# A change to a kernel

A Trainium2 kernel in raw Bass. Each change is traced through the code before it is run; then its result is given, and at the end why.

## The inputs

From the reference program:

~~~python
kernel_name = 'mk_hybrid_d1_jaxref_r4_de6e15'
~~~

The reference program's inputs, by name, type and shape:

~~~text
L0_attn_a_x: float32 [8, 512, 256]
L0_attn_a_ln1_g: float32 [256]
L0_attn_a_ln1_b: float32 [256]
L0_attn_a_ln2_g: float32 [256]
L0_attn_a_ln2_b: float32 [256]
L0_attn_a_rms_w: float32 [256]
L0_attn_a_in_proj_w: float32 [256, 512]
L0_attn_a_conv_w: float32 [256, 4]
L0_attn_a_conv_b: float32 [256]
L0_attn_a_x_proj_w: float32 [256, 96]
L0_attn_a_dt_proj_w: float32 [64, 256]
L0_attn_a_dt_proj_b: float32 [256]
L0_attn_a_A_log: float32 [256, 16]
L0_attn_a_D_param: float32 [256]
L0_attn_a_out_proj_w: float32 [256, 256]
L0_attn_a_ffn_w1: float32 [256, 1024]
L0_attn_a_ffn_b1: float32 [1024]
L0_attn_a_ffn_w2: float32 [1024, 256]
L0_attn_a_ffn_b2: float32 [256]
L0_attn_b_w_att_val: float32 [16, 16, 16]
L0_attn_b_wv_w: float32 [256, 256]
L0_attn_b_wv_b: float32 [256]
L0_attn_b_out_w: float32 [256, 256]
L0_attn_b_out_b: float32 [256]
L0_ffn_wf: float32 [256, 256]
L0_ffn_uf: float32 [256, 256]
L0_ffn_bf: float32 [256]
L0_ffn_wi: float32 [256, 256]
L0_ffn_ui: float32 [256, 256]
L0_ffn_bi: float32 [256]
L0_ffn_wc: float32 [256, 256]
L0_ffn_uc: float32 [256, 256]
L0_ffn_bc: float32 [256]
L0_ffn_wo: float32 [256, 256]
L0_ffn_uo: float32 [256, 256]
L0_ffn_bo: float32 [256]
L0_ffn_in_c: float32 [256]
~~~

## The kernel

This version passes the check below. Parts that the changes do not touch are left out, as marked.

~~~python
import numpy as np
import concourse.bass as bass
from concourse import mybir
from contextlib import ExitStack
F32 = mybir.dt.float32
BF16 = mybir.dt.bfloat16
ALU = mybir.AluOpType
ACT = mybir.ActivationFunctionType
AXIS = mybir.AxisListType
P = 128
D = 256
NB, L = 8, 512
NT = L // P
NF = D // P
NS = 16
SG = 4
# ... lines 17 to 22 left out
NH, HD = 16, 16
HU = NH // 2
# ... lines 25 to 38 left out
NU = 2 * NB
NSC = HU * NT
# ... lines 41 to 43 left out
    def up(self, ins, by=1):
        ins.then_inc(self.sem, by)
        self.n += by
def first_uses():
    place, who = {}, []
    def use(engine, name, b, count):
        for k in range(count):
            place[name, b, k] = len(who)
            who.append(engine)
    for i in range(-2, NB + 2):
        mid, front, back, gate = (0 <= i + d < NB for d in (1, 2, -1, -2))
# ... lines 55 to 74 left out
        if gate:
            use("dve", "gc", i - 2, 2)
        if back:
            use("dve", "ffn_out", i - 1, 2)
        if gate:
            use("dve", "gf", i - 2, 2)
        if front:
            use("act", "fturn", i + 2, 2)
    return place, who
def second_uses():
    place, who = {}, []
    def use(name, engine):
        place[name] = len(who)
# ... lines 88 to 122 stand in the diff
    use(("on", u), "act")
    use(("o", last, 0), "dve")
    use(("o", last, 1), "dve")
    use(("gturn", last, 0), "act")
    use(("gturn", last, 1), "act")
    use(("gf", last, 1), "act")
    use(("xwo", last, 0), "dve")
    use(("xwo", last, 1), "dve")
    return place, who
def build(nc, t_in, out):
    ctx = ExitStack()
    with ctx:
        sem = lambda name: ctx.enter_context(nc.semaphore(name))
        psum = ctx.enter_context(nc.psum_tensor("psum", [P, 8, L], F32))
        bank = lambda i: psum[:, i, :]
        halves = lambda v: v.rearrange("p (u d) -> p u d", u=2)
        kn = lambda ap: ap.rearrange("(k p) n -> p k n", p=P)
        rows_of = lambda ap: ap.rearrange("t p d -> p t d")
        dram = lambda name, shape, dt: nc.dram_tensor(name, shape, dt, kind="Internal").ap()
# ... lines 142 to 146 left out
        x1_dram, x3_dram = (dram(f"x_after_{n}", (NB, NT, P, D), F32) for n in ("mamba", "attention"))
        xwo1_dram, xwo2_dram = (dram(f"xwo_{n}", (NB, NT, P, D), F32) for n in ("first", "second"))
# ... lines 149 to 157 left out
        tok = lambda v: v.rearrange("p (t d) -> p t d", t=NT)
        feat = lambda v: v.rearrange("p (f t) -> p f t", f=NF)
# ... lines 160 to 175 left out
        over_tiles = lambda r: r.unsqueeze(1).to_broadcast([P, NT, D])
# ... lines 177 to 188 left out
        x_front, xi_pad = sb1("x_front", NT, D), sb1("xi_pad", NF, TAPS - 1 + L)
        sz = [sb1(f"sz{i}", NF, L) for i in range(2)]
        dbc, dd_out = sb1("dbc", L), sb1("dd_out", NF, 2, L)
        NSLOT = 6
        ddb = [sb1(f"ddb{i}", 2, L) for i in range(NSLOT)]
        bcb = [sb1(f"bcb{i}", 2, 2, L) for i in range(2)]
        dA = [psum[:, 2 * i:2 * i + 2, :] for i in range(2)]
        NHB = 8
        hb = [sb1(f"hb{i}", 2, L) for i in range(NHB)]
        T0, T1 = (sb1(f"front{i}", NT * D) for i in range(2))
        mid0, mid1 = (sb1(f"middle{i}", NT * D) for i in range(2))
# ... lines 200 to 206 stand in the diff
        mx = [sb2(f"mx{i}", NSC) for i in range(2)]
        nm, nm_parts = sb2("nm", P), sb2("nm_parts", 3, P, dt=BF16)
        rden = sb2("rden", NT, HU)
# ... lines 210 to 220 stand in the diff
        att = ExitStack()
        sb3 = lambda name, *shape, dt=F32: place(att, name, *shape, dt=dt)
        qp = [sb3(f"qp{i}", HU, L, dt=BF16) for i in range(3)]
        kp = [sb3(f"kp{i}", HU, L, dt=BF16) for i in range(3)]
        parts = [sb3(f"parts_sb{i}", 3, NF, L, dt=BF16) for i in range(2)]
        v_sb = [sb3(f"v_sb{i}", NT, NH, VW) for i in range(2)]
        att.close()
        out_x = [place(third, f"out_x{i}", NT, D) for i in range(NB - 1)]
        out_xwo = [place(third, f"out_xwo{i}", NT, D) for i in range(NB - 1)]
# ... lines 230 to 249 left out
        c2_init, x2_in, xwo_in = sem("c2_init"), [sem(f"x2_in{i}") for i in range(2)], [sem(f"xwo_in{i}") for i in range(2)]
        xc2_ok, th2_ok, x2_ok, a_var, a_rstd, xa_ok, x2b_ok = (sem(n) for n in ("xc2_ok", "th2_ok", "x2_ok", "a_var", "a_rstd", "xa_ok", "x2b_ok"))
        m2_pe, m2_act, m2_dve, cast_ok, sub_ok, v_ok = (sem(n) for n in ("m2_pe", "m2_act", "m2_dve", "cast_ok", "sub_ok", "v_ok"))
# ... lines 253 to 256 left out
        g_var, g_rstd, xr2_ok, p2_ok, c2_new = (sem(n) for n in ("g_var", "g_rstd", "xr2_ok", "p2_ok", "c2_new"))
        x3_sent, xwo2_sent = [sem(f"x3_sent{i}") for i in range(2)], [sem(f"xwo2_sent{i}") for i in range(2)]
# ... lines 259 to 284 left out
        def sp_first(e):
# ... lines 286 to 302 left out
            def bc_load(b, q):
# ... lines 304 to 306 left out
                src = bc_dram[b % 2].rearrange("(c s q g) t -> s q c (g t)", c=2, s=SG, q=2)
                for c in range(2):
                    e.dma_start(bcb[q][:, c].rearrange("p g t -> p (g t)"),
                                src[:, q, c].unsqueeze(0).to_broadcast([EB, SG, 2 * L])).then_inc(bc_in[q], 16)
            def dd_load(b, j):
# ... lines 312 to 318 left out
                e.dma_start(ddb[n % NSLOT], dd_dram[b % 2][j * EB:(j + 1) * EB].unsqueeze(1)
                            .to_broadcast([EB, SG, 2, L])).then_inc(dd_in[n % NSLOT], 16)
            for i in range(-2, NB + 2):
                s, mid, front, back, gate = (0 <= i + d < NB for d in (0, 1, 2, -1, -2))
# ... lines 323 to 333 left out
                if gate:
                    ring_out(e, "xwo", i - 2, 1)
                    e.dma_start(rows_of(xwo1_dram[i - 2]), tok(G2)).then_inc(xwo1_sent[(i - 2) % 2], 16)
# ... lines 337 to 346 left out
                if s:
# ... lines 348 to 351 left out
                    e.dma_start(xh_back, rows_of(xh_dram[i % 4])).then_inc(xh_back_in, 16)
# ... lines 353 to 367 left out
                if front:
# ... lines 369 to 372 left out
                    e.dma_start(rows_of(xh_dram[b % 4]), x_front).then_inc(xh_sent[b % 4], 16)
# ... lines 374 to 378 left out
                if back:
                    ring_out(e, "ffn_out", i - 1, 1)
                    e.dma_start(rows_of(x1_dram[i - 1]), x_back).then_inc(x1_sent[(i - 1) % 2], 16)
        def dve_first(e, own):
# ... lines 383 to 405 left out
            def first_front():
# ... lines 407 to 409 left out
                e.tensor_tensor(tok(T0), tok(T0), over_tiles(row("ln1_b")), ALU.add).then_inc(h_ok, 1)
                e.wait_ge(h_ok, 1)
                e.wait_ge(xn_ok, 1)
                e.tensor_tensor(x_front, x_front, tok(T0), ALU.add).then_inc(xh_ok, 1)
            def norm_moments(src, which, var):
                moments(src, bg_stats[which], bg_mv[which]).then_inc(var, 1)
# ... lines 416 to 462 left out
                own.up(e.scalar_tensor_tensor(bank(4), x, col("D", f), bank(4), ALU.mult, ALU.add))
# ... lines 464 to 466 left out
            def back_sum(b):
                e.wait_ge(xh_back_in, 16 * (b + 1))
                for u in range(2):
                    tiles = slice(2 * u, 2 * u + 2)
                    ring_done(e, "out", b, u)
                    e.tensor_tensor(xh_back[:, tiles, :], halves(ring("out", b, u)), xh_back[:, tiles, :], ALU.add).then_inc(r_dve, 1)
# ... lines 473 to 477 left out
            def back_new(b):
                e.wait_ge(xs_ok, b + 1)
                for u in range(2):
                    tiles = slice(2 * u, 2 * u + 2)
                    ring_done(e, "ffn_out", b, u)
                    e.tensor_tensor(x_back[:, tiles, :], halves(ring("ffn_out", b, u)), x_back[:, tiles, :], ALU.add).then_inc(r_dve, 1)
# ... lines 484 to 487 left out
            def gate_in(b):
                ring_out(e, "gi", b, 1)
                for f in range(NF):
                    e.wait_ge(gth_ok, 4 * b + f + 1)
                    e.scalar_tensor_tensor(feat(X1)[:, f, :], feat(X1)[:, f, :], 1.0, ring("gc", b, f), ALU.add, ALU.mult).then_inc(r_dve, 1)
            def gate_state(b):
# ... lines 494 to 498 left out
                for f in range(NF):
                    e.wait_ge(gth_ok, 4 * b + 3 + f)
                    e.scalar_tensor_tensor(c_state[:, f, :], ring("gf", b, f), 1.0, c_state[:, f, :], ALU.add, ALU.mult).then_inc(r_dve, 1)
# ... lines 502 to 506 left out
            for i in range(-1, NB + 2):
                s, mid, front, back, gate = (0 <= i + d < NB for d in (0, 1, 2, -1, -2))
# ... lines 509 to 539 left out
        def act_first(e, own):
# ... lines 541 to 624 left out
            def apply(src, dst, which, done):
                for t in range(NT):
                    ins = e.activation(dst[:, t, :], src[:, t, :], ACT.Identity, scale=bg_rs[which][:, t:t + 1], bias=bg_nb[which][:, t:t + 1])
                ins.then_inc(done, 1)
# ... lines 629 to 647 left out
            def gate_turned(b):
                for f in range(NF):
                    ring_done(e, "gturn", b, f)
                    e.activation(feat(X0)[:, f, :], ring("gturn", b, f), ACT.Copy).then_inc(r_act, 1)
            def gate_xwo(b):
                for u in range(2):
                    ring_done(e, "xwo", b, u)
                    e.activation(tok(G2)[:, 2 * u:2 * u + 2, :], halves(ring("xwo", b, u)), ACT.Copy).then_inc(r_act, 1)
            def gate_i(b):
                for f in range(NF):
                    ring_done(e, "gi", b, f)
                    e.activation(feat(X1)[:, f, :], ring("gi", b, f), ACT.Tanh, bias=half_bias[:, 2 + f:3 + f], scale=0.5).then_inc(r_act, 1)
            def gate_c(b):
                for f in range(NF):
                    ring_done(e, "gc", b, f)
                    e.activation(ring("gc", b, f), ring("gc", b, f), ACT.Tanh, bias=col("bc", f), scale=1.0).then_inc(gth_ok, 1)
            def gate_f(b):
                for f in range(NF):
                    ring_done(e, "gf", b, f)
                    e.activation(ring("gf", b, f), ring("gf", b, f), ACT.Tanh, bias=half_bias[:, f:f + 1], scale=0.5).then_inc(gth_ok, 1)
            for i in range(-2, NB + 2):
                s, mid, front, back, gate = (0 <= i + d < NB for d in (0, 1, 2, -1, -2))
# ... lines 670 to 728 left out
        def pool_first(e, own):
# ... lines 730 to 760 left out
            def front_scale(b):
# ... lines 762 to 764 left out
                e.tensor_tensor(tok(T0), tok(T0), over_tiles(row("ln1_b")), ALU.add).then_inc(h_ok, 1)
            def front_sum(b):
                e.wait_ge(h_ok, b + 1)
                e.wait_ge(xn_ok, b + 1)
                e.tensor_tensor(x_front, x_front, tok(T0), ALU.add).then_inc(xh_ok, 1)
# ... lines 770 to 796 left out
            for i in range(-2, NB + 2):
                s, mid, front, back, gate = (0 <= i + d < NB for d in (0, 1, 2, -1, -2))
# ... lines 799 to 830 left out
        def pe_first(e):
            e.wait_ge(w_small, 64)
            def turn(src, f, to):
# ... lines 834 to 844 left out
            def turned(name, b, src):
                for f in range(NF):
                    ring_free(e, name, b, f)
                    turn(tok(src), f, ring(name, b, f)).then_inc(r_pe, 1)
            def front(b):
# ... lines 850 to 902 left out
            def gate_turn(b):
                e.wait_ge(xr_ok, b + 1)
                turned("gturn", b, G0)
            def gate_xwo(b):
                if b == 0:
                    e.wait_ge(w_gate, 64)
                ring_out(e, "gturn", b, 1)
                for u in range(2):
                    ring_free(e, "xwo", b, u)
                    token_product(ring("xwo", b, u), u, feat(X0), wo).then_inc(r_pe, 1)
# ... lines 913 to 965 left out
        PLACE, WHO = second_uses()
        LAST_BANKS = (0, 1, 5, 6, 7)
        misc = lambda name: bank(2 + PLACE[name] % 3)
        def misc_done(e, name):
            e.wait_ge(m2_pe, PLACE[name] + 1)
        def misc_out(e, name):
            k = PLACE[name]
            if WHO[k] == "act":
                e.wait_ge(m2_act, WHO[:k + 1].count("act"))
            else:
                e.wait_ge(m2_dve, WHO[:k + 1].count("dve"))
# ... lines 977 to 983 left out
        def scores_at(p, s):
            u, n = (p + 1, 16 + s) if s < 16 else (p + 2, s - 16)
            return (u, n) if 0 <= u < NU else None
        def sp_second(e):
            e.wait_ge(yT_ok, 2 * NB)
            e.wait_ge(xh_sent[(NB - 1) % 4], 16 * ((NB - 1) // 4 + 1))
            e.dma_start(w_v, kn(t_in["w_v"])).then_inc(w_att, 16)
            e.dma_start(att_rows, t_in["att_rows"].partition_broadcast(P)).then_inc(w_att, 16)
            e.dma_start(w_o, kn(t_in["w_o"])).then_inc(w_att, 16)
            e.dma_start(w_q, t_in["w_q"].rearrange("p (f m) -> p f m", f=NF)).then_inc(w_att, 16)
            def x_load(b):
# ... lines 995 to 1002 stand in the diff
                i = b % 2
                if b >= 2:
                    for u in (2 * b - 4, 2 * b - 3):
# ... lines 1006 to 1015 left out
            def fetch(u):
                b, f, s = u // 2, u % 2, u % 3
                if u >= 3:
                    e.wait_ge(st_pe, NSC * (u - 2))
                for n, name, dst in ((1, "k", kp[s]), (0, "q", qp[s])):
                    e.wait_ge(part_sent[2 * n + b % 2], 96 * (b // 2 + 1))
                    r = 0
                    for cs in QK_ROWS[name]:
                        block = slice(r, r + len(cs) * HD)
# ... lines 1025 to 1030 stand in the diff
                b, odd = p // 2, p % 2
                if 0 <= p + 2 < NU:
                    fetch(p + 2)
                if odd and b + 2 < NB:
                    if b + 3 < NB and b + 3 >= 2:
# ... lines 1036 to 1044 stand in the diff
                    if u >= 2:
                        e.wait_ge(nm_in[(u - 2) % 3], 16 * ((u - 2) // 3 + 1))
                    e.dma_start(max_dram[u % 2].rearrange("c r t -> r c t"), nm_parts[0:NSC]).then_inc(nm_sent, 16)
                    e.wait_ge(nm_sent, 16 * (u + 1))
                    if u >= 3:
                        e.wait_ge(st_pe, NSC * (u - 2))
                    e.dma_start(qp[u % 3][NROW:NROW + 3, :, :],
                                max_dram[u % 2].rearrange("c (h r) t -> c h (r t)", h=HU)).then_inc(nm_in[u % 3], 16)
# ... lines 1053 to 1061 stand in the diff
                e.wait_ge(x3_sent[b % 2], 16 * (b // 2 + 1))
                e.dma_start(out_x[b], rows_of(x3_dram[b])).then_inc(out_in[b], 16)
                e.wait_ge(xwo2_sent[b % 2], 16 * (b // 2 + 1))
# ... lines 1065 to 1071 stand in the diff
        def dve_second(e, own):
            e.wait_ge(yT_ok, 2 * NB)
            e.wait_ge(w_att, 64)
            for u in range(2):
                e.wait_ge(cuo_pe, u + 1)
                e.tensor_tensor(cuo[:, 2 * u:2 * u + 2, :], halves(bank(5 + u)), att_rows[:, 2, :].unsqueeze(1).to_broadcast([P, 2, D]),
# ... lines 1078 to 1081 left out
            def spread(src, which, half):
                for t in (2 * half, 2 * half + 1):
                    ins = e.bn_stats(stats[which][:, t, :], src[:, t, :])
                own.up(ins)
            def spread_end(which, var):
                e.wait_ge(own.sem, own.n)
                for t in range(NT):
                    ins = e.bn_aggr(mv[which][:, t, :], stats[which][:, t, :])
                own.up(ins)
                e.wait_ge(own.sem, own.n)
                e.tensor_scalar(rstd[which].unsqueeze(2), mv[which][:, :, 1:2], EPS, None, ALU.add).then_inc(var, 1)
            def apply(src, dst, which, half):
                for t in (2 * half, 2 * half + 1):
                    ins = e.tensor_scalar(dst[:, t, :], src[:, t, :], mv[which][:, t, 0:1], rstd[which][:, t:t + 1],
                                          ALU.subtract, ALU.mult)
                return ins
# ... lines 1098 to 1125 left out
            def divide(u, k):
                misc_done(e, ("ends", u, k))
                p5 = misc(("ends", u, k)).rearrange("p (t h e) -> p t h e", t=2, e=VW)
                own.up(e.reciprocal(rden[:, 2 * k:2 * k + 2, :].unsqueeze(3), p5[:, :, :, HD:HD + 1]))
                e.wait_ge(own.sem, own.n)
                if u > 0:
                    misc_done(e, ("on", u - 1))
                for t in (2 * k, 2 * k + 1):
                    ins = e.tensor_tensor(on[:, t, :].rearrange("p (h e) -> p h e", e=HD), p5[:, t % 2, :, 0:HD],
                                          rden[:, t, :].unsqueeze(2).to_broadcast([P, HU, HD]), ALU.mult)
                ins.then_inc(m2_dve, 1)
            def x3_add(b, k):
                if k == 0:
# ... lines 1139 to 1161 stand in the diff
                    e.wait_ge(sub_ok, 2)
                    e.tensor_tensor(feat(H0), feat(A2), parts[0][:, 0, :, :], ALU.subtract).then_inc(sub_ok, 1)
                else:
                    e.wait_ge(cast_ok, 4)
# ... lines 1166 to 1177 stand in the diff
                    e.wait_ge(sub_ok, 1 if n else 3)
                elif n == 1:
                    src = feat(A1)
                    misc_out(e, ("turn", 0, 1))
                else:
                    src = feat(A2)
                    misc_out(e, ("q", 0, 1))
                e.tensor_copy(parts[n][:, c, :, :], src).then_inc(cast_ok, 1)
            def v_add(b, t):
                if b == 0 and t == 0:
                    e.wait_ge(set_v, 4)
                    e.wait_ge(w_att, 64)
                if b >= 2 and t == 0:
                    e.wait_ge(pv_pe, 8 * (2 * b - 2))
                misc_done(e, ("v", b, t // 2))
                ps = halves(misc(("v", b, t // 2)))
                ins = e.tensor_tensor(v_sb[b % 2][:, t, :, 0:HD], ps[:, t % 2, :].rearrange("p (h e) -> p h e", e=HD),
                                      att_rows[:, 0, :].rearrange("p (h e) -> p h e", e=HD), ALU.add)
                if t % 2 == 1:
                    ins.then_inc(m2_dve, 1)
            def gate_p(b, f):
                misc_out(e, ("gi", b, f))
                misc_out(e, ("gc", b, f))
                e.scalar_tensor_tensor(feat(H0)[:, f, :], feat(H0)[:, f, :], 1.0, feat(H3)[:, f, :], ALU.add, ALU.mult).then_inc(p2_ok, 1)
# ... lines 1202 to 1208 left out
            def gate_state(b, f):
# ... lines 1210 to 1212 left out
                e.scalar_tensor_tensor(c_state[:, f, :], feat(H3)[:, f, :], 0.5, feat(H0)[:, f, :], ALU.mult, ALU.add).then_inc(c2_new, 1)
            for p in range(-4, NU):
                b, odd = p // 2, p % 2
                end, front, gate, out_, val = 0 <= p - 1 < NU, b + 2 < NB, 0 <= b - 1 < NB, 0 <= b - 1 < NB, 0 <= b + 1 < NB
                for s in range(NSC):
                    if scores_at(p, s):
                        top(p, s)
                    if s in (0, 1) and odd and front:
                        front_apply(b + 2, s)
                    if s == 0 and not odd and 0 <= b - 2 < NB:
                        gate_keep(b - 2, 1)
                    if s in (1, 2) and not odd and 0 <= b - 2 < NB:
# ... lines 1225 to 1260 stand in the diff
                if p == -3:
                    first_cast(1, 0)
                    first_cast(1, 1)
                    first_cast(0, 0)
# ... lines 1265 to 1267 left out
            last = NB - 1
            gate_keep(last - 1, 1)
            gate_state(last - 1, 0)
            values_out(NU - 1, 1)
            gate_state(last - 1, 1)
# ... lines 1273 to 1280 left out
            for f in range(NF):
                e.wait_ge(last_act, 3 + f)
                e.scalar_tensor_tensor(feat(H0)[:, f, :], feat(H0)[:, f, :], 1.0, feat(H3)[:, f, :], ALU.add, ALU.mult).then_inc(p2_ok, 1)
# ... lines 1284 to 1294 left out
            def out_sum(b):
                if b == 0:
                    e.wait_ge(cuo_ok, 4)
                if b < last:
                    e.wait_ge(out_in[b], 32)
                    e.tensor_tensor(out_xwo[b], out_xwo[b], cuo, ALU.add).then_inc(out_dve, 1)
                else:
                    e.wait_ge(xwo2_sent[(b - 1) % 2], 16 * ((b - 1) // 2 + 1))
                    for k in range(2):
                        misc_done(e, ("xwo", b, k))
                        tiles = slice(2 * k, 2 * k + 2)
                        ins = e.tensor_tensor(tok(H2)[:, tiles, :], halves(misc(("xwo", b, k))), cuo[:, tiles, :], ALU.add)
# ... lines 1307 to 1313 stand in the diff
            for b in range(NB):
                if b + 2 < NB:
                    out_sum(b + 2)
                out_add(b)
        def act_second(e, own):
# ... lines 1319 to 1322 left out
            def weigh(p, s):
                n = NSC * p + s
                e.wait_ge(st_pe, n + 1)
                if n >= NPW:
                    e.wait_ge(pv_pe, (n - NPW) // 4 + 1)
                e.activation(pw[n % NPW], bank(5 + n % 2), ACT.Exp, scale=HD ** -0.5).then_inc(exp_ok, 1)
            def front_tanh(b):
                e.wait_ge(xc2_ok, b + 1)
                e.activation(xw[b % 2], xw[b % 2], ACT.Tanh).then_inc(th2_ok, 1)
            def front_turned(b, f):
# ... lines 1333 to 1336 left out
                e.activation(feat(A1)[:, f, :], misc(("turn", b, f)), ACT.Copy).then_inc(m2_act, 1)
            def front_q(b, f):
# ... lines 1339 to 1341 left out
                e.activation(feat(A2)[:, f, :], misc(("q", b, f)), ACT.Copy).then_inc(m2_act, 1)
            def cast(b, n, c, f):
                if c == 0:
                    src = feat(A1 if n else A2)
                    misc_out(e, ("turn" if n else "q", b, f))
                else:
                    src = feat(A0)
# ... lines 1349 to 1355 left out
            def on_out(u):
# ... lines 1357 to 1359 left out
                e.activation(oT[:, u % 2, :], misc(("on", u)), ACT.Copy).then_inc(m2_act, 1)
            def gate_turned(b, f):
                misc_done(e, ("gturn", b, f))
                e.activation(feat(H1)[:, f, :], misc(("gturn", b, f)), ACT.Copy).then_inc(m2_act, 1)
            def gate_xwo(b, k):
                if b > 0:
                    e.wait_ge(xwo2_sent[(b - 1) % 2], 16 * ((b - 1) // 2 + 1))
                misc_done(e, ("xwo", b, k))
                e.activation(tok(H2)[:, 2 * k:2 * k + 2, :], halves(misc(("xwo", b, k))), ACT.Copy).then_inc(m2_act, 1)
            def gate_act(b, f, name, dst, scale, bias):
# ... lines 1370 to 1374 left out
                e.activation(feat(dst)[:, f, :], misc((name, b, f)), ACT.Tanh, bias=bias(f), scale=scale).then_inc(m2_act, 1)
            bias_i, bias_c, bias_f = lambda f: half_bias[:, 2 + f:3 + f], lambda f: col("bc", f), lambda f: half_bias[:, f:f + 1]
            for p in range(-4, NU):
                b, odd = p // 2, p % 2
                end, front, gate = 0 <= p - 1 < NU, b + 2 < NB, 0 <= b - 1 < NB
                split = odd and front and b + 2 > 0
                for s in range(NSC):
                    if 0 <= p < NU:
                        weigh(p, s)
                    if s == 1 and odd and gate:
                        gate_act(b - 1, 0, "gi", H0, 0.5, bias_i)
                    if s == 5 and odd and gate:
# ... lines 1387 to 1393 stand in the diff
                    if s in (13, 14) and odd and front:
                        front_q(b + 2, s - 13)
                    if s in (15, 16) and split:
                        cast(b + 2, 1, 1, s - 15)
                    if s == 17 and odd and gate:
                        gate_act(b - 1, 0, "gc", H3, 1.0, bias_c)
                    if s in (18, 19) and split:
                        cast(b + 2, 0, 0, s - 18)
                    if s == 19 and not odd and front:
                        front_tanh(b + 2)
                    if s == 22 and odd and gate:
# ... lines 1405 to 1414 stand in the diff
            on_out(NU - 1)
            for f in range(NF):
                gate_turned(last, f)
            for n, (dst, scale, bias) in enumerate([(H0, 0.5, bias_i), (H3, 1.0, bias_c), (H3, 0.5, bias_f)]):
                for f in range(NF):
                    if n == 2:
                        e.wait_ge(p2_ok, 2 * last + f + 1)
# ... lines 1422 to 1424 left out
                    else:
                        misc_done(e, ("gf", last, 1))
                        e.activation(feat(dst)[:, f, :], misc(("gf", last, 1)), ACT.Tanh, bias=bias(f), scale=scale).then_inc(m2_act, 1)
# ... lines 1428 to 1431 left out
        def pool_second(e, own):
# ... lines 1433 to 1435 left out
            for i in range(2):
                e.wait_ge(set_v, i + 1)
                e.memset(v_sb[i][:, :, :, HD:HD + 1], 1.0).then_inc(set_v, 1)
# ... lines 1439 to 1454 left out
            def front_xw(b):
                if b == 1:
                    e.wait_ge(sub_ok, 4)
                e.wait_ge(xwo_in[b % 2], 16 * (b // 2 + 1))
                e.tensor_tensor(xw[b % 2], xw[b % 2], cuo, ALU.add).then_inc(xc2_ok, 1)
# ... lines 1460 to 1472 stand in the diff
                    if n:
                        misc_done(e, ("turn", b, 1))
                    else:
                        e.wait_ge(sub_ok, 4 * b + 2)
                    e.tensor_tensor(feat(A0), feat(A1 if n else A2), parts[n][:, 0, :, :], ALU.subtract).then_inc(sub_ok, 1)
                else:
                    e.wait_ge(cast_ok, 4 * b + (2 if n else 4))
                    e.tensor_tensor(parts[n][:, 2, :, :], feat(A0), parts[n][:, 1, :, :], ALU.subtract).then_inc(sub_ok, 1)
            for p in range(-4, NU):
                b, odd = p // 2, p % 2
                front, gate = b + 2 < NB, not odd and 0 <= b - 1 < NB
                if not odd and front and b + 2 > 0:
# ... lines 1485 to 1504 left out
        def pe_second(e):
            def turn(src, f, to):
# ... lines 1507 to 1533 left out
            def max_turn(u):
                e.wait_ge(max_dve, used.n - 1 if u + 1 < NU else used.n)
# ... lines 1536 to 1547 left out
            def values(u, g):
                b, f, q, kt = u // 2, u % 2, g // 4, g % 4
                e.wait_ge(exp_ok, NSC * u + 4 * g + 4)
                if g == 0:
                    misc_out(e, ("v", b, 1))
                if kt == 0 and 2 * u + q > 0:
                    e.wait_ge(ot_ok, 2 * u + q)
                for hh in range(4):
                    ins = e.matmul(bank(7)[hh * VW:(hh + 1) * VW, :], v_sb[b % 2][:, kt, f * HU + q * 4 + hh, :],
                                   pw[(NSC * u + 4 * g + hh) % NPW], start=kt == 0, stop=kt == NT - 1)
                ins.then_inc(pv_pe, 1)
            def end_turn(u, k):
                e.wait_ge(ot_ok, 2 * u + 2)
                misc_free(e, ("ends", u, k))
                for t in (2 * k, 2 * k + 1):
                    for q in range(2):
                        at = (t % 2 * 2 + q) * P
                        ins = e.transpose(misc(("ends", u, k))[:, at:at + P], ot[u % 2][:, q, t * P:(t + 1) * P], ident)
                ins.then_inc(m2_pe, 1)
# ... lines 1567 to 1572 left out
            def token_tile(name, b, t, lhsT, rhs):
                k = t // 2
                if t % 2 == 0:
                    misc_free(e, (name, b, k))
                ins = product(halves(misc((name, b, k)))[:, t % 2, :], [(lhsT[:, j, t * P:(t + 1) * P], rhs[:, j, :]) for j in range(NF)])
                if t % 2 == 1:
                    ins.then_inc(m2_pe, 1)
            def end_out(b, t):
                if t == 0:
                    misc_out(e, ("on", 2 * b + 1))
                token_tile("o", b, t, oT, w_o)
            def front_turn(b, f):
                e.wait_ge(xa_ok, 2 * b + 2)
                misc_free(e, ("turn", b, f))
                turn(tok(A0), f, misc(("turn", b, f))).then_inc(m2_pe, 1)
            def front_q(b, f):
                misc_out(e, ("turn", b, 1))
                misc_free(e, ("q", b, f))
                product(misc(("q", b, f)), [(w_q[:, f, :], feat(A1)[:, f, :])]).then_inc(m2_pe, 1)
            def gate_turn(b, f):
                e.wait_ge(xr2_ok, 2 * b + 2)
                misc_free(e, ("gturn", b, f))
                turn(tok(H0), f, misc(("gturn", b, f))).then_inc(m2_pe, 1)
            def gate_xwo(b, t):
                if t == 0:
                    misc_out(e, ("gturn", b, 1))
                token_tile("xwo", b, t, feat(H1), wo)
            def gate_term(b, name, g, f, k):
                if k == 0:
                    if b == 0:
                        e.wait_ge(c2_init, 1 + NF)
                    else:
                        e.wait_ge(c2_new, 2 * b)
                    misc_free(e, (name, b, f))
                w = slice(g * D + f * P, g * D + (f + 1) * P)
                l, r = (wx[:, k, w], feat(H1)[:, k, :]) if k < 2 else (uh[:, k - 2, w], c_state[:, k - 2, :])
# ... lines 1609 to 1614 stand in the diff
                for s in range(NSC):
                    if 0 <= p < NU:
                        shifted(p, s)
                    if scores_at(p, s):
                        score(p, s)
# ... lines 1620 to 1654 stand in the diff
                        gate_term(b - 1, "gi", 1, 0, s - 29)
            last, u = NB - 1, NU - 1
            def last_state(n):
                if n == 0:
                    e.wait_ge(c2_new, 2 * last)
                    e.wait_ge(max_dve, used.n)
                to, w = gate_bank(n)
                for k in range(NF):
                    e.matmul(to, uh[:, k, w], c_state[:, k, :], start=k == 0, stop=False)
            def gate_bank(n):
# ... lines 1665 to 1670 stand in the diff
            last_state(0)
            last_state(1)
            end_on(u)
            last_state(2)
            for t in range(NT):
                end_out(last, t)
            last_state(3)
            last_state(4)
            gate_turn(last, 0)
            gate_turn(last, 1)
            misc_free(e, ("gf", last, 1))
# ... lines 1682 to 1689 left out
                token_tile("xwo", last, t, feat(H1), wo)
# ... lines 1691 to 1716 left out
def kernel(**inputs):
# ... lines 1718 to 1730 left out
    att_rows = np.stack([g("wv_b"), g("out_b"), f("bo")])
# ... lines 1732 to 1753 left out
~~~

## The check

Each version is built for the chip and then run in the instruction-level simulator with its race detector on. The run must end, and the outputs must be finite and agree with the reference within bounds. A version can fail by a data race, a semaphore race, a deadlock, NaN or inf, wrong values, a read of memory that it has not written, or a refusal by the build. The simulator fills memory that was never written with NaN and refuses most reads of bytes that still belong to an earlier tile. The race detector takes semaphore waits and drains, with what follows from them, as order. Queue order serves between TensorE's matmuls and transposes, except in the row-tile case below; on another engine it does not order a compute instruction's write after an earlier compute instruction's read, whatever the distance. It also counts as data races, when nothing orders them, two engines on one PSUM bank and 32-partition quadrant, reads included; two matmuls from different row tiles of one tiling mode into one bank and quadrant; and two Pool instructions in which different Q7 cores both read or both write the same 16 partitions, the cores being counted from each operand's start partition. A wait on an engine's compute instruction covers its earlier compute instructions. Most reads of SBUF or PSUM bytes last written under another tensor's name are refused, padding included.

## Change 1, to the kernel above

~~~diff
--- before.py
+++ after.py
@@ -88,35 +88,48 @@
         who.append(engine)
     for p in range(-4, NU):
         b, odd = p // 2, p % 2
-        end, front, gate = 0 <= p - 1 < NU, odd and b + 2 < NB, 0 <= b - 1 < NB
-        if odd and gate:
-            use(("gi", b - 1, 1), "act")
-        if end:
-            use(("ends", p - 1, 0), "dve")
-            use(("ends", p - 1, 1), "dve")
-        if front:
-            use(("turn", b + 2, 0), "act")
-            use(("turn", b + 2, 1), "act")
-        if end:
-            use(("on", p - 1), "act")
-        if front:
-            use(("q", b + 2, 0), "act")
-            use(("q", b + 2, 1), "act")
-        if odd and gate:
-            for name in ("gc", "gf"):
-                use((name, b - 1, 0), "act")
-                use((name, b - 1, 1), "act")
-        if not odd and end:
-            use(("o", b - 1, 0), "dve")
-            use(("o", b - 1, 1), "dve")
-        if not odd and 0 <= b + 1 < NB:
-            use(("v", b + 1, 0), "dve")
-            use(("v", b + 1, 1), "dve")
-        if not odd and gate:
-            for name in ("gturn", "xwo"):
-                use((name, b - 1, 0), "act")
-                use((name, b - 1, 1), "act")
-            use(("gi", b - 1, 0), "act")
+        end, front, gate, v = 0 <= p - 1 < NU, b + 2 < NB, 0 <= b - 1 < NB, 0 <= b + 1 < NB
+        if odd:
+            if gate:
+                use(("gi", b - 1, 1), "act")
+            if end:
+                use(("ends", p - 1, 0), "dve")
+                use(("ends", p - 1, 1), "dve")
+            if front:
+                use(("turn", b + 2, 0), "act")
+                use(("turn", b + 2, 1), "act")
+            if p == NU - 1:
+                use(("xwo", b - 1, 0), "act")
+            if end:
+                use(("on", p - 1), "act")
+            if p == NU - 1:
+                use(("xwo", b - 1, 1), "act")
+            if front:
+                use(("q", b + 2, 0), "act")
+                use(("q", b + 2, 1), "act")
+            if gate:
+                for name in ("gc", "gf"):
+                    use((name, b - 1, 0), "act")
+                    use((name, b - 1, 1), "act")
+        else:
+            if 0 <= b - 2 < NB:
+                use(("xwo", b - 2, 0), "act")
+                use(("xwo", b - 2, 1), "act")
+            if v:
+                use(("v", b + 1, 0), "dve")
+            if end:
+                use(("ends", p - 1, 0), "dve")
+                use(("ends", p - 1, 1), "dve")
+            if v:
+                use(("v", b + 1, 1), "dve")
+            if end:
+                use(("on", p - 1), "act")
+                use(("o", b - 1, 0), "dve")
+                use(("o", b - 1, 1), "dve")
+            if gate:
+                use(("gturn", b - 1, 0), "act")
+                use(("gturn", b - 1, 1), "act")
+                use(("gi", b - 1, 0), "act")
     last, u = NB - 1, NU - 1
     use(("ends", u, 0), "dve")
     use(("ends", u, 1), "dve")
@@ -200,7 +213,7 @@
         first.close()
         second = ExitStack()
         sb2 = lambda name, *shape, dt=F32: place(second, name, *shape, dt=dt)
-        NPW = 10
+        NPW = 12
         pw = [sb2(f"pw{i}", L) for i in range(NPW)]
         ot = [sb2(f"ot{i}", 2, L) for i in range(2)]
         on, oT = sb2("on", NT, HU * HD), sb2("oT", NF, L)
@@ -210,11 +223,13 @@
         H0, H1, H2, H3 = (sb2(f"second{i}", NT * D) for i in range(4))
         A0, A1 = (sb2(f"attend{i}", NT * D) for i in range(2))
         back_words = NF * D + NF * HID + HID // P * D + 2 * NT * D + 2 * NF * L + 7 * NT * D
-        filler = sb2("filler", back_words - NPW * L - 4 * L - NT * HU * HD - NF * L - 2 * NSC - P - 3 * P // 2 - NT * HU - 6 * NT * D)
+        back_used = NPW * L + 4 * L + NT * HU * HD + NF * L + 2 * NSC + P + 3 * P // 2 + NT * HU + 6 * NT * D
+        filler = sb2("filler", max(0, back_words - back_used)) if back_words > back_used else None
+        x2_more = sb2("x2_3", NT, D)
         w_v, w_o, w_q = sb2("w_v", NF, D), sb2("w_o", NF, D), sb2("w_q", NF, P)
         att_rows, cuo = sb2("att_rows", len(ATT_ROWS), D), sb2("cuo", NT, D)
         x2 = [sb2(f"x2_{i}", NT, D) for i in range(3)]
-        xs = [sb2(f"xs{i}", NT, D) for i in range(2)]
+        x2.append(x2_more)
         xw = [sb2(f"xw{i}", NT, D) for i in range(2)]
         A2 = sb2("attend2", NT * D)
         third = ExitStack()
@@ -995,8 +1010,11 @@
                 i = b % 2
                 if b >= 2:
                     e.wait_ge(x2_ok, b - 1)
+                if b >= 4:
+                    e.wait_ge(xr2_ok, 2 * (b - 3))
+                    e.wait_ge(x3_sent[i], 16 * ((b - 4) // 2 + 1))
                 e.wait_ge(x1_sent[i], 16 * (b // 2 + 1))
-                e.dma_start(xs[i], rows_of(x1_dram[b])).then_inc(x2_in[i], 16)
+                e.dma_start(x2[b % 4], rows_of(x1_dram[b])).then_inc(x2_in[i], 16)
                 e.wait_ge(xwo1_sent[i], 16 * (b // 2 + 1))
                 e.dma_start(xw[i], rows_of(xwo1_dram[b])).then_inc(xwo_in[i], 16)
             def send(b, n, c):
@@ -1025,6 +1043,9 @@
                         e.dma_start(dst[block], part_dram[b % 2][n, f, cs[0]:cs[-1] + 1].rearrange("c e h t -> (c e) h t")
                                     ).then_inc(qk_in[s], 16)
                         r = block.stop
+            def xwo_store(b):
+                misc_out(e, ("xwo", b, 1))
+                e.dma_start(rows_of(xwo2_dram[b]), tok(H2)).then_inc(xwo2_sent[b % 2], 16)
             x_load(0)
             x_load(1)
             for p in range(-4, NU):
@@ -1036,9 +1057,11 @@
                         x_load(b + 3)
                     for c in range(3):
                         send(b + 2, 1, c)
+                if not odd and 0 <= b - 2 < NB:
+                    xwo_store(b - 2)
                 if not odd and 0 <= b - 1 < NB:
                     misc_out(e, ("o", b - 1, 1))
-                    e.dma_start(rows_of(x3_dram[b - 1]), x2[(b - 1) % 3]).then_inc(x3_sent[(b - 1) % 2], 16)
+                    e.dma_start(rows_of(x3_dram[b - 1]), x2[(b - 1) % 4]).then_inc(x3_sent[(b - 1) % 2], 16)
                 if 0 <= p + 1 < NU:
                     u = p + 1
                     e.wait_ge(nm_ok, u + 1)
@@ -1053,9 +1076,7 @@
                 if odd and b + 2 < NB:
                     for c in range(3):
                         send(b + 2, 0, c)
-                if not odd and 0 <= b - 1 < NB:
-                    misc_out(e, ("xwo", b - 1, 1))
-                    e.dma_start(rows_of(xwo2_dram[b - 1]), tok(H2)).then_inc(xwo2_sent[(b - 1) % 2], 16)
+            xwo_store(NB - 2)
             e.wait_ge(pv_pe, 8 * NU)
             e.wait_ge(x2_ok, NB)
             for b in range(NB - 1):
@@ -1065,7 +1086,7 @@
                 e.dma_start(out_xwo[b], rows_of(xwo2_dram[b])).then_inc(out_in[b], 16)
             for b in range(NB):
                 e.wait_ge(out_ok, b + 1)
-                src = out_x[b] if b < NB - 1 else x2[b % 3]
+                src = out_x[b] if b < NB - 1 else x2[b % 4]
                 e.dma_start(out[b].rearrange("(t p) d -> p t d", p=P), src).then_inc(out_sent[b % 2], 16)
             for i in range(2):
                 e.wait_ge(out_sent[i], 16 * NB // 2)
@@ -1139,23 +1160,23 @@
                     e.wait_ge(x2b_ok, b + 1)
                 tiles = slice(2 * k, 2 * k + 2)
                 misc_done(e, ("o", b, k))
-                ins = e.tensor_tensor(x2[b % 3][:, tiles, :], halves(misc(("o", b, k))), x2[b % 3][:, tiles, :], ALU.add)
+                ins = e.tensor_tensor(x2[b % 4][:, tiles, :], halves(misc(("o", b, k))), x2[b % 4][:, tiles, :], ALU.add)
                 ins.then_inc(m2_dve, 1)
             def x3_stats(b, k):
                 misc_out(e, ("o", b, k))
-                spread(x2[b % 3], 1, k)
+                spread(x2[b % 4], 1, k)
             def x3_apply(b, k):
                 e.wait_ge(g_rstd, b + 1)
                 if b > 0:
                     e.wait_ge(c2_new, 2 * b)
-                apply(x2[b % 3], tok(H0), 1, k).then_inc(xr2_ok, 1)
+                apply(x2[b % 4], tok(H0), 1, k).then_inc(xr2_ok, 1)
             def first_x2():
                 e.wait_ge(cuo_ok, 2)
                 e.wait_ge(xwo_in[0], 16)
                 e.tensor_tensor(xw[0], xw[0], cuo, ALU.add).then_inc(xc2_ok, 1)
                 e.wait_ge(th2_ok, 1)
                 e.wait_ge(x2_in[0], 16)
-                e.tensor_tensor(x2[0], xs[0], xw[0], ALU.add).then_inc(x2_ok, 1)
+                e.tensor_tensor(x2[0], x2[0], xw[0], ALU.add).then_inc(x2_ok, 1)
             def first_sub(c):
                 if c == 1:
                     e.wait_ge(cast_ok, 3)
@@ -1166,12 +1187,12 @@
                     e.tensor_tensor(parts[0][:, 2, :, :], feat(H0), parts[0][:, 1, :, :], ALU.subtract).then_inc(sub_ok, 1)
             def front_stats(b, k):
                 e.wait_ge(x2_ok, b + 1)
-                spread(x2[b % 3], 0, k)
+                spread(x2[b % 4], 0, k)
             def front_apply(b, k):
                 e.wait_ge(a_rstd, b + 1)
                 if b > 0:
                     e.wait_ge(sub_ok, 4 * b)
-                apply(x2[b % 3], tok(A0), 0, k).then_inc(xa_ok, 1)
+                apply(x2[b % 4], tok(A0), 0, k).then_inc(xa_ok, 1)
             def first_cast(n, c):
                 if c:
                     src = feat(A0 if n else H0)
@@ -1225,36 +1246,36 @@
                         gate_state(b - 2, s - 1)
                     if s == 3 and end:
                         values_out(p - 1, 1)
-                    if s in (6, 7) and end:
-                        divide(p - 1, s - 6)
-                    if s in (13, 15) and not odd and gate:
-                        x3_add(b - 1, (s - 13) // 2)
-                    if s in (14, 16) and not odd and gate:
-                        x3_stats(b - 1, (s - 14) // 2)
+                    if s == 7 and not odd and val:
+                        v_add(b + 1, 0)
+                        v_add(b + 1, 1)
+                    if s in ((6, 7) if odd else (8, 9)) and end:
+                        divide(p - 1, s - (6 if odd else 8))
+                    if s in (13, 14) and not odd and val:
+                        v_add(b + 1, s - 11)
+                    if s in (15, 17) and not odd and gate:
+                        x3_add(b - 1, (s - 15) // 2)
+                    if s in (16, 19) and not odd and gate:
+                        x3_stats(b - 1, (s - 16) // 3)
                     if s == 17 and 0 <= p + 1 < NU:
                         minus(p + 1)
-                    if s == 17 and not odd and gate:
-                        spread_end(1, g_var)
                     if s in (18, 19) and 0 <= p + 1 < NU:
                         minus_part(p + 1, s - 17)
-                    if s in (18, 19) and not odd and val:
-                        v_add(b + 1, s - 18)
                     if s == 19 and odd and gate:
                         gate_p(b - 1, 0)
                     if s == 20 and 0 <= p < NU:
                         values_out(p, 0)
-                    if s in (21, 22) and not odd and gate:
-                        x3_apply(b - 1, s - 21)
-                    if s == 23 and not odd and val:
-                        v_add(b + 1, 2)
-                        v_add(b + 1, 3)
+                    if s == 21 and not odd and gate:
+                        spread_end(1, g_var)
                     if s == 23 and odd and gate:
                         gate_p(b - 1, 1)
-                    if s in (25, 26) and not odd and front:
-                        if b + 2 == 0 and s == 25:
+                    if s in (24, 25) and not odd and gate:
+                        x3_apply(b - 1, s - 24)
+                    if s in (26, 27) and not odd and front:
+                        if b + 2 == 0 and s == 26:
                             first_x2()
-                        front_stats(b + 2, s - 25)
-                    if s == 27 and not odd and front:
+                        front_stats(b + 2, s - 26)
+                    if s == 28 and not odd and front:
                         spread_end(0, a_var)
                     if s == 28 and odd and gate:
                         gate_keep(b - 1, 0)
@@ -1307,7 +1328,7 @@
                     ins.then_inc(out_dve, 1)
             def out_add(b):
                 e.wait_ge(out_tanh, b + 1)
-                x, y = (out_x[b], out_xwo[b]) if b < last else (x2[b % 3], tok(H2))
+                x, y = (out_x[b], out_xwo[b]) if b < last else (x2[b % 4], tok(H2))
                 e.tensor_tensor(x, x, y, ALU.add).then_inc(out_ok, 1)
             out_sum(0)
             out_sum(1)
@@ -1387,7 +1408,11 @@
                         gate_act(b - 1, 1, "gi", H0, 0.5, bias_i)
                     if s in (8, 9) and odd and front:
                         front_turned(b + 2, s - 8)
-                    if s == 10 and end:
+                    if s in (2, 5) and not odd and 0 <= b - 2 < NB:
+                        gate_xwo(b - 2, (s - 2) // 3)
+                    if s in (9, 13) and p == NU - 1:
+                        gate_xwo(b - 1, (s - 9) // 4)
+                    if s == (10 if odd else 12) and end:
                         on_out(p - 1)
                     if s in (11, 12) and split:
                         cast(b + 2, 1, 0, s - 11)
@@ -1405,10 +1430,8 @@
                         gate_act(b - 1, 1, "gc", H3, 1.0, bias_c)
                     if s in (23, 24) and split:
                         cast(b + 2, 0, 1, s - 23)
-                    if s in (24, 25) and not odd and gate:
-                        gate_turned(b - 1, s - 24)
-                    if s in (27, 29) and not odd and gate:
-                        gate_xwo(b - 1, (s - 27) // 2)
+                    if s in (27, 28) and not odd and gate:
+                        gate_turned(b - 1, s - 27)
                     if s in (26, 30) and odd and gate:
                         gate_act(b - 1, (s - 26) // 4, "gf", H3, 0.5, bias_f)
             last = NB - 1
@@ -1460,13 +1483,10 @@
             def front_x2(b):
                 e.wait_ge(th2_ok, b + 1)
                 e.wait_ge(x2_in[b % 2], 16 * (b // 2 + 1))
-                if b >= 3:
-                    e.wait_ge(xr2_ok, 2 * (b - 2))
-                    e.wait_ge(x3_sent[(b - 3) % 2], 16 * ((b - 3) // 2 + 1))
-                e.tensor_tensor(x2[b % 3], xs[b % 2], xw[b % 2], ALU.add).then_inc(x2_ok, 1)
+                e.tensor_tensor(x2[b % 4], x2[b % 4], xw[b % 2], ALU.add).then_inc(x2_ok, 1)
             def front_bias(b):
                 e.wait_ge(xa_ok, 2 * b + 2)
-                e.tensor_tensor(x2[b % 3], x2[b % 3], over_tiles(att_rows[:, 1, :]), ALU.add).then_inc(x2b_ok, 1)
+                e.tensor_tensor(x2[b % 4], x2[b % 4], over_tiles(att_rows[:, 1, :]), ALU.add).then_inc(x2b_ok, 1)
             def sub(b, n, c):
                 if c == 1:
                     e.wait_ge(cast_ok, 4 * b + (1 if n else 3))
@@ -1609,6 +1629,7 @@
                 ins = e.matmul(misc((name, b, f)), l, r, start=k == 0, stop=k == 3)
                 if k == 3:
                     ins.then_inc(m2_pe, 1)
+            xwo_at, v_at = {0: 0, 1: 1, 3: 2, 4: 3}, {5: 0, 6: 1, 9: 2, 12: 3}
             for p in range(-4, NU):
                 b, odd = p // 2, p % 2
                 end, front, gate = 0 <= p - 1 < NU, odd and b + 2 < NB, 0 <= b - 1 < NB
@@ -1620,35 +1641,41 @@
                     if s == 17 and 0 <= p + 1 < NU:
                         max_turn(p + 1)
                     if s == 2 and end:
+                        values(p - 1, 6)
                         values(p - 1, 7)
-                    if s % 4 == 2 and s >= 6 and 0 <= p < NU:
-                        values(p, (s - 6) // 4)
+                    if s in (10, 18, 26) and 0 <= p < NU:
+                        values(p, (s - 10) // 4)
+                        values(p, (s - 10) // 4 + 1)
                     if s == 0 and odd and gate:
                         gate_term(b - 1, "gi", 1, 0, 3)
                     if 1 <= s < 5 and odd and gate:
                         gate_term(b - 1, "gi", 1, 1, s - 1)
-                    if s in (5, 6) and end:
-                        end_turn(p - 1, s - 5)
+                    if s in xwo_at and not odd and 0 <= b - 2 < NB:
+                        gate_xwo(b - 2, xwo_at[s])
+                    if s in v_at and not odd and 0 <= b + 1 < NB:
+                        token_tile("v", b + 1, v_at[s], feat(A1), w_v)
+                    if s in ((5, 6) if odd else (7, 8)) and end:
+                        end_turn(p - 1, s - (5 if odd else 7))
                     if s in (7, 8) and front:
                         front_turn(b + 2, s - 7)
-                    if s == 9 and end:
+                    if s in (7, 8) and p == NU - 1:
+                        gate_xwo(b - 1, s - 7)
+                    if s == (9 if odd else 11) and end:
                         end_on(p - 1)
+                    if s in (11, 12) and p == NU - 1:
+                        gate_xwo(b - 1, s - 9)
                     if s in (11, 12) and front:
                         front_q(b + 2, s - 11)
-                    if 11 <= s < 15 and not odd and end:
-                        end_out(b - 1, s - 11)
+                    if 13 <= s < 17 and not odd and end:
+                        end_out(b - 1, s - 13)
                     if 13 <= s < 17 and odd and gate:
                         gate_term(b - 1, "gc", 2, 0, s - 13)
-                    if 15 <= s < 19 and not odd and 0 <= b + 1 < NB:
-                        token_tile("v", b + 1, s - 15, feat(A1), w_v)
                     if 18 <= s < 22 and odd and gate:
                         gate_term(b - 1, "gc", 2, 1, s - 18)
-                    if s in (23, 24) and not odd and gate:
-                        gate_turn(b - 1, s - 23)
+                    if s in (26, 27) and not odd and gate:
+                        gate_turn(b - 1, s - 26)
                     if 22 <= s < 26 and odd and gate:
                         gate_term(b - 1, "gf", 0, 0, s - 22)
-                    if 25 <= s < 29 and not odd and gate:
-                        gate_xwo(b - 1, s - 25)
                     if 26 <= s < 30 and odd and gate:
                         gate_term(b - 1, "gf", 0, 1, s - 26)
                     if 29 <= s and not odd and gate:
@@ -1665,6 +1692,7 @@
                 f, g = n % 2, (1, 2, 0)[n // 2]
                 to = bank(LAST_BANKS[n]) if n < 5 else misc(("gf", last, 1))
                 return to, slice(g * D + f * P, g * D + (f + 1) * P)
+            values(u, 6)
             values(u, 7)
             end_turn(u, 0)
             end_turn(u, 1)
~~~

### Trace

1. Hunks in order.
- `second_uses`: odd and even p get separate orders. xwo(b-2) leads even p, v0 comes before ends, v1 between ends and on. At p=15, xwo(6) surrounds on.
- Allocation: NPW goes 10 to 12, the filler becomes optional, x2 gets four slots, and xs is gone.
- `x_load`: DMA straight into x2[b%4], with new waits on xr2_ok and x3_sent for b>=4.
- SP: `xwo_store(b-2)` at even p, x3 store from x2[%4], `xwo_store(6)` after the loop.
- DVE: %4 indices, v_add, divide, x3 and front steps moved.
- ACT: gate_xwo, on_out and gate_turned moved.
- Pool: `front_x2` works in place and loses its waits on xr2_ok and x3_sent.
- PE: values paired; xwo, v, ends, on, o and gturn moved; values(u,6) added at the tail.

2. PE order against the places, even p=2b. PE issues xwo0 (s 0,1), xwo1 (3,4), v0 (5,6), ends0 (7), ends1 (8), v1 (9 and 12), on (11), o (13-16), gturn (26,27), gi0 (29). With ends0=K, v1 is K+2 and on is K+3. `v_at` has t=3 at s=12, after end_on at s=11, so end_on's increment can take m2_pe to K+3, which is what misc_done(v1) awaits. Can DVE read v1's bank during the t=3 matmul? v_add(b+1,2) stands at DVE s=13 behind `top(p, s)`, which consumes score(p,13), and PE issues that score after the s=12 tile. The body of top is left out; if it waits for its own score, that wait covers the tile. ACT's on_out needs K+4, which requires both increments. No fault is shown here.

3. Consumer order. DVE: v0 s=7, ends 8,9, v1 13,14, o 15,17. ACT: xwo 2,5, on 12, gturn 27,28. Both match WHO. At p=15: PE xwo0 7,8, on 9, xwo1 11,12; ACT 9, 10, 13. They match too. Reuse after three: v1 frees v0 (DVE s=7), on frees ends0, o1 frees v1 (s=14, PE s=15), and gturn0 frees on. No cycle.

4. values and the pw ring. Values run at s=10 (g 0,1), 18 (2,3), 26 (4,5) and the next s=2 (6,7). Exp at s=8 needs pv_pe >= 8p, reached at PE s=2. Exp 12 needs 8p+1, given at s=10; exp 20 needs 8p+3, given at 18; exp 28 needs 8p+5, given at 26; next exp 4 needs g6, given at s=2. Values g=4 at s=26 waits for values_out at DVE s=20. The tail has 6 and 7. v_add(B,0) needs 8(2B-2) values, complete at PE s=2 of p=2B-2. This closes.

5. Space. Used words were 15264 with NPW=10 and are now 16288. HID is left out; a growth of 1024 words plus x2_3 (1024), less xs (2048) and whatever filler is dropped, adds nothing to the total. H0 to H3, A0 and A1 move up 1024 words over first-stage buffers whose layout and closing waits are left out, so no fault can be shown from the printed lines.

6. H1 and H2. xwo(b-2) reads H1 at PE s<=4; ACT overwrites H1 at s=27 after misc_done on xwo1. H2: `e.wait_ge(xwo2_sent[(b - 1) % 2], ...)` in gate_xwo makes store b-1 complete before H2 is rewritten, and it also keeps the xwo2_sent increments apart. Store 5 is issued at p=14, before gate_xwo(6) at p=15.

7. x2 slots. x_load(B) runs at odd p with b=B-3. For B=4 (p=3): xr2_ok >= 2 and x3_sent[0] >= 16, so store 0 is complete. B=5: x3_sent[1] >= 16, store 1. B=6: x3_sent[0] >= 32, store 2. B=7 (p=9): x3_sent[1] >= 32, store 3. Each old slot is free of its DVE readers and its store. `x2_ok >= b-1` keeps the x2_in loads of one parity apart.

8. Which waits vanished with the Pool block? Old front_x2(b) waited on `x3_sent[(b - 3) % 2]` for store b-3: b=3..7 covered stores 0..4. New x_load covers stores b-4 for b=4..7, that is 0..3 only. Does anything now await store 4 before store 6, on the same semaphore x3_sent[0], is issued?

9. SP issues store 4 at p=10 and store 6 at p=14. Between them SP waits on misc_out for xwo and o, nm_ok, nm_in, nm_sent, st_pe, part_sent, qk_in, cast_ok, sub_ok and xwo2_sent-free issue steps; none is x3_sent. No x_load remains, since b+3<NB stops at p=9. Slot x2[0], which store 4 reads, has no later writer, as block 8 does not exist. The m2 chain orders DVE's o(6) before store 6. Previously front_x2(7) waited for 48, and x2_ok carried that into block 7's and 6's later work at p=14.

10. The consequence comes in the final SP loop. For b=4: `e.wait_ge(x3_sent[b % 2], 16 * (b // 2 + 1))` is x3_sent[0] >= 48. Stores 0 and 2 give 32; stores 4 and 6 each give sixteen separate increments. If both are in flight at once, any sixteen of those 32 meet 48. The Trainium skill's DMA page states this hazard: two DMAs in flight sharing one semaphore let the later one's early engine completions fill the count, and issue on one queue does not order completion. The load of x3_dram[4] would then rest on an ambiguous wait. Could an earlier wait shut it? b=0 to 3 wait for at most 32 on this semaphore; `pv_pe` and `x2_ok` do not concern it. No other wait on this semaphore closes it.

11. Parity 1: stores 1, 3, 5. Store 1 is awaited by x_load(5) and store 3 by x_load(7), before store 5 at p=12. Only parity 0 lacks such a wait, for store 4.

12. Weighing. The orders, banks and rings hold as far as printed. The missing wait on x3_sent[0] for store 4 exists on every schedule, so the detector will likely report increments from stores 4 and 6 that can both meet the wait for 48 on x3_sent[0]. An unordered read of x3_dram[4] would follow from that same wait. Timing would probably leave the values right, with four units of work between the stores. The shifted aliases in step 5 are a lesser, unshown risk of a data race. Forecast: a semaphore race.

Verdict before the run: it fails with a semaphore race (chance of passing: 12 in 100).

### Result

The version failed with a data race.

~~~text
RaceCondition: Single-core race (core 0)
READ(second1) without proper synchronization with prior op WRITE(second1) which is Activation instruction #880, but this READ is only synchronized with Activation instructions through #879.
Prior Instruction I-2952 : ACT Activation wait:S[m2_pe]>=27 out=[dt.float32@second1_set:[[1024, 128], [1, 512]]] in=[dt.float32@psum_set+2048:[[4096, 128], [1, 512]], 0, 1, 0] func=ActivationFunctionType.Copy  update:S[m2_act]++1
Current Instruction I-12005 :  PE Matmult wait:S[m2_dve]>=12 out=[dt.float32@psum_set+1536:[[4096, 128], [1, 512]]] in=[dt.float32@second1_set:[[1024, 128], [1, 512]], dt.float32@wx_set+256:[[1536, 128], [1, 128]]] start_tensor_calc=True stop_tensor_calc=False tile_size=(128, 128) tile_position=(0, 0) 
~~~

## Trying a fix

ACT's #880 is `gate_turned(0, 0)` at p=2, copying bank 4 into H1 (`second1`). The PE read writes bank 3 with `wx` offset 256: `gate_term(0, "gi", 1, 0, 0)`. Its `m2_dve` >= 12 is `misc_free`, for o1, three places earlier; it says nothing of ACT. Formerly `gate_xwo`'s `misc_out` of gturn1 stood before gi on PE. The change moved it to p=4, after gi. The first gi term must await gturn1 itself, which covers both H1 halves; later PE terms follow. A deleted wait is also step 8's: `front_x2` no longer awaits x3 store 4 before store 6. SP should await the previous store of that parity before issuing the next.

~~~diff
--- before.py
+++ after.py
@@ -1062,4 +1062,6 @@
                 if not odd and 0 <= b - 1 < NB:
                     misc_out(e, ("o", b - 1, 1))
+                    if b > 2:
+                        e.wait_ge(x3_sent[(b - 1) % 2], 16 * ((b - 1) // 2))
                     e.dma_start(rows_of(x3_dram[b - 1]), x2[(b - 1) % 4]).then_inc(x3_sent[(b - 1) % 2], 16)
                 if 0 <= p + 1 < NU:
@@ -1625,4 +1627,6 @@
                         e.wait_ge(c2_new, 2 * b)
                     misc_free(e, (name, b, f))
+                    if name == "gi" and f == 0:
+                        misc_out(e, ("gturn", b, 1))
                 w = slice(g * D + f * P, g * D + (f + 1) * P)
                 l, r = (wx[:, k, w], feat(H1)[:, k, :]) if k < 2 else (uh[:, k - 2, w], c_state[:, k - 2, :])
~~~

ACT copies gturn1 at s=28 and needs PE only through s=28, so the gi wait at s=29 makes no cycle. Store 6 awaits 48 on `x3_sent[0]`, given by stores 0, 2 and 4, so the final wait for 48 is clear. No space or `m2` count changes. The remaining risk is a later alias over shifted buffers or an order in left-out lines that the stop near p=2 hid. Chance of passing: 80 in 100.

The patched version passed the check.

The pass confirms that no fault is left for the check; the version was not run on a chip. The `misc_out` hunk cures the reported fault and gives up gi0's start before gturn1 is copied. The need for the SP hunk is not proven. For stores 2 to 5 it repeats waits that `x_load` already made; only store 6 gets a new wait.

## Why change 1 failed

The deciding rule comes from the code and from the Trainium skill's overview page, which says that engines synchronise only through semaphores: a PE read of H1 needs a wait that covers the ACT copy filling it. Before the change, the wait inside `gate_xwo(b - 1, 0)` at s=25 also protected the gi products at s=29, because they follow it on PE. On a chip a late copy would let the matmul use stale H1; that was not run.

The trace in hindsight. Step 6 is true as far as it goes but left out the deciding order. It says "xwo(b-2) reads H1 at PE s<=4; ACT overwrites H1 at s=27", so it checked the new write against the old reads, but never the first read after the new write. Step 2 had listed "gturn (26,27)" and "gi0 (29)", and `gate_term` prints `feat(H1)[:, k, :]`. Asking which wait travelled with the moved `gate_xwo` would have exposed the fault. Step 3 checked only consumer order and bank reuse, where gi0 needs o1, not gturn. Step 12's "The orders, banks and rings hold as far as printed" was false: the printed lines no longer order the gi products after the copies into H1.

Steps 8 to 10 named a semaphore race on `x3_sent[0]`. The printed lines show no wait on `x3_sent[0]` between store 4's issue and store 6, and the DMA page describes the hazard for two DMAs in flight on one semaphore. No run reported it: the first stopped near p=2, and the patched version has the added wait. Step 12's claim that it exists on every schedule was therefore too strong with lines left out, and its forecast named a fault other than the one reported.

To carry over. When a block is moved later on an engine, list the waits inside it and every later instruction that relied on one of them, whether it reads or writes the buffer. A PSUM slot wait three places back need not cover the copy that feeds a matmul operand.
